# DLRM embedding lookups, pairwise interactions and a three-layer top MLP

A Trainium2 kernel in raw Bass, and a series of changes to it. Each change is traced through the code, then its result is given.

The kernel handles 2048 samples as eight pairs of 128-row tiles. Ten small tables stay in SBUF, split into two parts, and are looked up by one-hot matmuls; sixteen tables are gathered by GpSimd into `rows` and transposed by PE, and table `X` is gathered in pair 0 and looked up after that. ScalarE and VectorE move the four `emb_ps` banks into `embT`, PE forms per-sample Gram blocks, VectorE unpacks them into `z`, and the MLP of one pair runs during the next pair. A tail after the loop runs the last pair's MLP, its first two layers through the `emb_ps` banks. Every cross-engine order is a counting semaphore such as `emb_filled`, `s_looked`, `mlp_filled`, `tail_filled`, `tail_act` or `tail_dve`.

## The inputs

The reference program's inputs, by name, type and shape:

~~~text
dense_ctx: float32 [2048, 16]
ids: int32 [2048, 27]
tbl_0: float32 [1000, 128]
tbl_1: float32 [1250, 128]
tbl_2: float32 [1000, 128]
tbl_3: float32 [1000, 128]
tbl_4: float32 [1250, 128]
tbl_5: float32 [1250, 128]
tbl_6: float32 [125000, 128]
tbl_7: float32 [12500, 128]
tbl_8: float32 [1250, 128]
tbl_9: float32 [12500, 128]
tbl_10: float32 [1250, 128]
tbl_11: float32 [1250, 128]
tbl_12: float32 [1250, 128]
tbl_13: float32 [1250, 128]
tbl_14: float32 [1250, 128]
tbl_15: float32 [12500, 128]
tbl_16: float32 [1000, 128]
tbl_17: float32 [12500, 128]
tbl_18: float32 [1000, 128]
tbl_19: float32 [12500, 128]
tbl_20: float32 [1000, 128]
tbl_21: float32 [1250, 128]
tbl_22: float32 [12500, 128]
tbl_23: float32 [1000, 128]
tbl_24: float32 [1000, 128]
tbl_25: float32 [1000, 128]
tbl_26: float32 [1000, 128]
W_top1: float32 [367, 512]
b_top1: float32 [512]
W_top2: float32 [512, 256]
b_top2: float32 [256]
W_top3: float32 [256, 1]
~~~

## The kernel

This version passes the check below.

~~~python
from contextlib import ExitStack
import numpy as np
import concourse.bass as bass
from concourse import mybir
F32 = mybir.dt.float32
F32R = mybir.dt.float32r
I32 = mybir.dt.int32
ALU = mybir.AluOpType
ACT = mybir.ActivationFunctionType
P = 128
B, NF, D, CTX = 2048, 27, 128, 16
H1, H2 = 512, 256
TILES = 2
PAIRS = B // (TILES * P)
W = TILES * P
SIZES = [1000, 1250, 1000, 1000, 1250, 1250, 125000, 12500, 1250, 12500, 1250, 1250, 1250, 1250,
         1250, 12500, 1000, 12500, 1000, 12500, 1000, 1250, 12500, 1000, 1000, 1000, 1000]
MM_ROWS, CH = 1000, 8
MP = MM_ROWS // CH
NM = 10
MM_TABLES = [f for f in range(NF) if SIZES[f] == MM_ROWS][:NM]
XR, XCH, XHALVES = 1250, 10, 2
XH = XCH // XHALVES
X = SIZES.index(XR)
IDS_TABLES = MM_TABLES + [X]
GATHERED = [f for f in range(NF) if f not in IDS_TABLES]
NG = len(GATHERED)
SLOTS = GATHERED + IDS_TABLES
PARTS = 2
OH = 4
EMB_STAGES = 6
NE = NM + XHALVES
LOOK_TABLES = 2
LOOK = NM // LOOK_TABLES
TR = [range(0, 4), range(4, 8), range(8, 12), range(12, 16)]
NT = len(TR)
XJOB = LOOK
JOBS = LOOK + 1 + TILES * NT
EMB_BANKS = 4
BANK = [k % EMB_BANKS for k in range(JOBS)]
BY_DVE = (LOOK + 1) * [0] + TILES * [0, 1, 0, 1]
DVE_JOBS = sum(BY_DVE)
ACT_JOBS = JOBS - DVE_JOBS
IDS = [range(0, 2), range(2, OH), range(OH, NM + 1)]
CALLS_AFTER = [{3: 6}, {3: 8}]
def ids_part(k):
    return sum(k >= part.stop for part in IDS)
def row_job(t, k):
    return LOOK + 1 + t * NT + k
NJ = NF - 1
Q, G = 4, 32
SHIFTS, RUN = NF // 2, 9
PAIRS_CH = SHIFTS * RUN
KCH = NF // RUN
CTX_CH = [P - PAIRS_CH, CTX - (P - PAIRS_CH), 0]
K1 = [PAIRS_CH + n for n in CTX_CH]
JEXT = NF + SHIFTS
SLOT = NF
COLS = 32
MLP_JOBS = 6
BANKS = 2
TAIL_MOVES = 5
N1, N2 = H1 // P, H2 // P
def first_layer_rows():
    rows = []
    for c in range(KCH):
        for s in range(1, SHIFTS + 1):
            for r in range(RUN):
                i = c * RUN + r
                a, b = sorted((SLOTS[i], SLOTS[(i + s) % NF]))
                rows.append(b * (b - 1) // 2 + a)
        rows += [NF * (NF - 1) // 2 + sum(CTX_CH[:c]) + k for k in range(CTX_CH[c])]
    return rows
def dlrm_tower(nc, ids, ids_mm, ident_in, dense_ctx, tables, W1, b1, W2, b2, W3, out):
    with ExitStack() as ctx:
        def sb(name, shape, dt):
            return ctx.enter_context(nc.sbuf_tensor(name, shape, dt))
        def ps(name, shape):
            return ctx.enter_context(nc.psum_tensor(name, shape, F32))
        def sem(name):
            return ctx.enter_context(nc.semaphore(name))
        def sb_view(tile, first, dims, start=0, count=P):
            full = tile[:]
            pitch = full.ap[0][0]
            return bass.AP(full.tensor, start * pitch + first, [[pitch, count], *dims])
        ident = sb("ident", [P, P], F32)
        row_of = sb("row_of", [P, CH + XCH], F32)
        row_of_i = sb("row_of_i", [P, CH + XCH], I32)
        w1_sb = sb("w1_sb", [P, KCH, H1], F32)
        w2_sb = sb("w2_sb", [P, N1, H2], F32)
        w3_sb = sb("w3_sb", [P, N2], F32)
        b1_sb = sb("b1_sb", [P, N1], F32)
        b2_sb = sb("b2_sb", [P, N2], F32)
        parts = sb("parts", [P, NM, PARTS, CH * D], F32R)
        x_parts = sb("x_parts", [P, PARTS, XCH * D], F32R)
        idx = sb("idx", [P, TILES, NF], I32)
        rows = sb("rows", [P, TILES, NG, D], F32)
        x_rows = sb("x_rows", [P, TILES, D], F32)
        ids_b = sb("ids_b", [P, NM + 1, W], I32)
        onehot = sb("onehot", [P, OH, CH, W], F32R)
        embT = sb("embT", [P, TILES, P * SLOT + COLS - NF], F32)
        turned = sb("turned", [P, JEXT * 32], F32)
        z = sb("z", [P, TILES, KCH, P], F32)
        zT = sb("zT", [P, KCH, W], F32)
        h1 = sb("h1", [P, N1, W], F32)
        h2 = sb("h2", [P, N2, W], F32)
        y = sb("y", [1, W], F32)
        stage = [sb_view(embT, t * (P * SLOT + COLS - NF) + k * CH * D, [[1, CH * D]])
                 for t in range(TILES) for k in range(EMB_STAGES // TILES)] + [
            turned[:, 0:CH * D], sb_view(h1, 0, [[1, CH * D]]),
            sb_view(w1_sb, 0, [[1, CH * D]]), sb_view(w2_sb, 0, [[1, CH * D]])]
        x_stage = turned[:, 0:XCH * D]
        emb_ps = [ps(f"emb_ps{k}", [P, 512]) for k in range(EMB_BANKS)]
        gram_ps = ps("gram_ps", [P, G * COLS])
        mlp_ps = [ps(f"mlp_ps{k}", [P, 512]) for k in range(2)]
        s_const = sem("s_const")
        s_ident = sem("s_ident")
        s_x = sem("s_x")
        s_x_stage = sem("s_x_stage")
        s_x_high = sem("s_x_high")
        s_x_low = sem("s_x_low")
        s_w1 = sem("s_w1")
        s_stage = [sem(f"s_stage{k}") for k in range(NM)]
        s_high = sem("s_high")
        s_low = sem("s_low")
        s_rowi = sem("s_rowi")
        s_row = sem("s_row")
        s_pad = sem("s_pad")
        s_idx = [sem(f"s_idx{t}") for t in range(TILES)]
        s_ids = [sem(f"s_ids{h}") for h in range(len(IDS))]
        s_ctx = sem("s_ctx")
        s_rows = [[sem(f"s_rows{t}_{k}") for k in range(NT)] for t in range(TILES)]
        pool_waited = sem("pool_waited")
        gathers_written = sem("gathers_written")
        sp_waited = sem("sp_waited")
        s_onehot = sem("s_onehot")
        s_looked = sem("s_looked")
        emb_filled = sem("emb_filled")
        emb_act = sem("emb_act")
        emb_dve = sem("emb_dve")
        gram_filled = sem("gram_filled")
        s_turned = sem("s_turned")
        s_ext = sem("s_ext")
        s_z = sem("s_z")
        mlp_filled = sem("mlp_filled")
        mlp_moved = sem("mlp_moved")
        s_out = sem("s_out")
        tail_filled = sem("tail_filled")
        tail_act = sem("tail_act")
        tail_dve = sem("tail_dve")
        def past(eng, s, value):
            if not (isinstance(value, int) and value <= 0):
                eng.wait_ge(s, value)
        def sweep(eng, body):
            body(0, True, False)
            with eng.Fori(1, PAIRS - 1) as p:
                body(p, False, False)
            body(PAIRS - 1, False, True)
        def sweep_alike(eng, body):
            body(0, True)
            with eng.Fori(1, PAIRS) as p:
                body(p, False)
        def wait_moved(eng, p, job):
            by_dve = sum(BY_DVE[:job + 1])
            if BY_DVE[job]:
                eng.wait_ge(emb_dve, p * DVE_JOBS + by_dve)
            else:
                eng.wait_ge(emb_act, p * ACT_JOBS + job + 1 - by_dve)
        def looked(p, k):
            if isinstance(p, int) and p == 0:
                return k + 1
            return p * (LOOK + 1) + k
        def slot_free(eng, p, e):
            if e % LOOK_TABLES:
                eng.wait_ge(emb_filled, p * JOBS + e // LOOK_TABLES + 1)
            else:
                eng.wait_ge(s_looked, looked(p, e // LOOK_TABLES))
        def lookup_views(k):
            pitch = P * SLOT + COLS - NF
            return (sb_view(embT, NG + LOOK_TABLES * k, [[1, LOOK_TABLES], [pitch, TILES], [SLOT, P]]),
                    emb_ps[BANK[k]][:].rearrange("d (f t b) -> d f t b", f=LOOK_TABLES, t=TILES))
        def x_views():
            pitch = P * SLOT + COLS - NF
            return (sb_view(embT, NG + NM, [[pitch, TILES], [SLOT, P]]),
                    emb_ps[BANK[XJOB]][:, 0:W].rearrange("d (t b) -> d t b", t=TILES))
        def row_views(t, k):
            n = len(TR[k])
            return (sb_view(embT, t * (P * SLOT + COLS - NF) + TR[k][0], [[1, n], [SLOT, P]]),
                    emb_ps[BANK[row_job(t, k)]][:, 0:n * P].rearrange("d (f b) -> d f b", f=n))
        def load_in_two(eng, dst, src, landed):
            n = src.shape[0]
            for a, b in ((0, n // 16 * 16), (n // 16 * 16, n)):
                if a < b:
                    eng.dma_start(dst[a:b, :], src[a:b, :]).then_inc(landed, 16)
        block = ctx.enter_context(nc.Block())
        @block.sync
        def _(sp):
            def load_ids(p, h):
                a, b = IDS[h].start, IDS[h].stop
                src = ids_mm[bass.ds(p, 1), a * W:b * W].rearrange("one n -> (one n)")
                sp.dma_start(ids_b[:, a:b, :].rearrange("p f w -> p (f w)"), src.partition_broadcast(P)
                             ).then_inc(s_ids[h], 16)
            def ids_read(p, h):
                if isinstance(p, int) and p == 0:
                    sp.wait_ge(s_onehot, IDS[h].stop if h < 2 else NM)
                else:
                    sp.wait_ge(s_onehot, NM + (p - 1) * NE + (IDS[h].stop if h < 2 else NE))
            def load_idx(p, t):
                sp.dma_start(idx[:, t, :], ids[bass.ts(p * TILES + t, P), :]).then_inc(s_idx[t], 16)
            def load_table(k):
                src = tables[MM_TABLES[k]].rearrange("(p c) d -> p (c d)", c=CH)
                load_in_two(sp, stage[k], src, s_stage[k])
            def store_y(p):
                sp.dma_start(out[bass.ts(p, W), :].rearrange("n o -> o n"), y[:]).then_inc(s_out, 16)
            sp.sem_inc(s_out, 16)
            load_idx(0, 0)
            load_idx(0, 1)
            load_ids(0, 0)
            load_table(0)
            load_table(1)
            load_ids(0, 1)
            load_table(2)
            load_table(3)
            load_ids(0, 2)
            load_table(4)
            sp.dma_start(ident[:], ident_in).then_inc(s_ident, 16)
            for k in range(5, NM):
                load_table(k)
            for h in range(2):
                ids_read(0, h)
                load_ids(1, h)
            sp.wait_ge(s_low, EMB_STAGES + 1)
            load_in_two(sp, x_stage, tables[X].rearrange("(p c) d -> p (c d)", c=XCH), s_x_stage)
            sp.wait_ge(s_low, NM)
            for c in range(KCH):
                at = sum(K1[:c])
                load_in_two(sp, w1_sb[:, c, :], W1[at:at + K1[c], :], s_w1)
            sp.dma_start(w2_sb[:], W2.rearrange("(k p) n -> p k n", p=P)).then_inc(s_const, 16)
            with nc.allow_non_contiguous_dma(reason="short vectors, once"):
                sp.dma_start(w3_sb[:], W3.rearrange("(k p) n -> p (k n)", p=P)).then_inc(s_const, 16)
                sp.dma_start(b1_sb[:], b1.rearrange("(k p) -> p k", p=P)).then_inc(s_const, 16)
                sp.dma_start(b2_sb[:], b2.rearrange("(k p) -> p k", p=P)).then_inc(s_const, 16)
            def body(p, first, last):
                if not last and not first:
                    for h in range(2):
                        ids_read(p, h)
                        load_ids(p + 1, h)
                if first:
                    sp.wait_ge(s_pad, 1)
                past(sp, mlp_filled, (p - 1) * MLP_JOBS + TILES)
                src = dense_ctx[bass.ts(p, W), :].rearrange("(t p) c -> p t c", p=P)
                for c in range(KCH):
                    if CTX_CH[c]:
                        at = sum(CTX_CH[:c])
                        sp.dma_start(z[:, :, c, PAIRS_CH:PAIRS_CH + CTX_CH[c]], src[:, :, at:at + CTX_CH[c]]
                                     ).then_inc(s_ctx, 16)
                if not last:
                    for t in range(TILES):
                        for k in range(NT):
                            sp.wait_ge(s_rows[t][k], (p + 1) * 16 * len(TR[k]))
                            sp.sem_inc(sp_waited, 1)
                        if first:
                            sp.wait_ge(s_x, 16 * TILES)
                        load_idx(p + 1, t)
                        if t == 0:
                            ids_read(p, 2)
                            load_ids(p + 1, 2)
                if not first:
                    sp.wait_ge(mlp_moved, BANKS + p * MLP_JOBS)
                    store_y(p - 1)
            sweep(sp, body)
            sp.wait_ge(tail_act, TAIL_MOVES)
            store_y(PAIRS - 1)
            sp.wait_ge(s_out, (PAIRS + 1) * 16)
        @block.gpsimd
        def _(pool):
            pool.iota(row_of_i[:, 0:CH], [[1, CH]], base=0, channel_multiplier=CH).then_inc(s_rowi, 1)
            pool.iota(row_of_i[:, CH:], [[1, XCH]], base=0, channel_multiplier=XCH).then_inc(s_rowi, 1)
            def one_queued(n):
                past(pool, gathers_written, n - 1)
                pool.sem_inc(pool_waited, 1)
            def keep_step(p, t, k):
                if isinstance(p, int) and p == 0:
                    if t == 0 and k == 3:
                        pool.wait_ge(s_looked, 1)
                    elif t and k == 0:
                        pool.wait_ge(emb_filled, 1)
                    elif t and k == 1:
                        pool.wait_ge(s_looked, 2)
                    elif t:
                        pool.wait_ge(emb_filled, k)
                elif t == 0:
                    if k == 1:
                        pool.wait_ge(emb_filled, (p - 1) * JOBS + row_job(0, NT - 1) + 1)
                    elif k == 2:
                        pool.wait_ge(gram_filled, (p - 1) * TILES + 1)
                    elif k == 3:
                        pool.wait_ge(emb_filled, (p - 1) * JOBS + row_job(1, NT - 1) + 1)
                elif k == 0:
                    pool.wait_ge(gram_filled, p * TILES)
                else:
                    pool.wait_ge(emb_filled, p * JOBS + k)
                pool.sem_inc(pool_waited, 1)
            def body(p, first, last):
                extra = 0 if first else TILES
                for t in range(TILES):
                    pool.wait_ge(s_idx[t], (p + 1) * 16)
                    for k in range(NT):
                        past(pool, emb_filled, (p - 1) * JOBS + row_job(t, k) + 1)
                        pool.sem_inc(pool_waited, 1)
                        keep_step(p, t, k)
                        for n in TR[k]:
                            f = GATHERED[n]
                            one_queued((p * TILES + t) * NG + n + (TILES if first and t else extra))
                            pool.indirect_dma_start(rows[:, t, n, :], None, tables[f],
                                                    bass.IndirectOffsetOnAxis(idx[:, t, f:f + 1], 0),
                                                    engine_sem=gathers_written
                                                    ).then_inc(s_rows[t][k], 16)
                    if first and t == 0:
                        pool.wait_ge(s_idx[1], 16)
                        for t2 in range(TILES):
                            one_queued(NG + t2)
                            pool.indirect_dma_start(x_rows[:, t2, :], None, tables[X],
                                                    bass.IndirectOffsetOnAxis(idx[:, t2, X:X + 1], 0),
                                                    engine_sem=gathers_written
                                                    ).then_inc(s_x, 16)
            sweep(pool, body)
        @block.scalar
        def _(act):
            def split_high(k):
                act.wait_ge(s_stage[k], 32)
                nc.scalar.activation(parts[0:MP, k, 0, :], stage[k][0:MP, :], ACT.Copy).then_inc(s_high, 1)
            def split_x_high():
                act.wait_ge(s_x_stage, 32)
                nc.scalar.activation(x_parts[0:MP, 0, :], x_stage[0:MP, :], ACT.Copy).then_inc(s_x_high, 1)
            def move_lookup(p, k):
                act.wait_ge(emb_filled, p * JOBS + k + 1)
                if isinstance(p, int) and p == 0 and k == 0:
                    act.wait_ge(s_low, EMB_STAGES)
                nc.scalar.activation(*lookup_views(k), ACT.Copy).then_inc(emb_act, 1)
            def move_x(p):
                act.wait_ge(emb_filled, p * JOBS + XJOB + 1)
                nc.scalar.activation(*x_views(), ACT.Copy).then_inc(emb_act, 1)
            def move_rows(p, t, k):
                act.wait_ge(emb_filled, p * JOBS + row_job(t, k) + 1)
                nc.scalar.activation(*row_views(t, k), ACT.Copy).then_inc(emb_act, 1)
            def move_z(p, t):
                act.wait_ge(mlp_filled, p * MLP_JOBS + t + 1)
                nc.scalar.activation(zT[:, :, t * P:(t + 1) * P],
                                     mlp_ps[t][:, 0:KCH * P].rearrange("k (c b) -> k c b", c=KCH),
                                     ACT.Copy).then_inc(mlp_moved, 1)
            def bias_relu(dst, bias, p, job, ns):
                act.wait_ge(mlp_filled, p * MLP_JOBS + job + 1)
                for m, n in enumerate(ns):
                    last = nc.scalar.activation(dst[:, n, :], mlp_ps[job % 2][:, m * W:(m + 1) * W], ACT.Relu,
                                                bias=bias[:, n:n + 1])
                last.then_inc(mlp_moved, 1)
            def move_y(p):
                act.wait_ge(mlp_filled, (p + 1) * MLP_JOBS)
                act.wait_ge(s_out, (p + 1) * 16)
                nc.scalar.activation(y[:], mlp_ps[1][0:1, 0:W], ACT.Copy).then_inc(mlp_moved, 1)
            def tail_relu(dst, bias, t, bank, ns, filled):
                act.wait_ge(tail_filled, filled)
                for n in ns:
                    last = nc.scalar.activation(dst[:, n, t * P:(t + 1) * P], emb_ps[bank][:, n * P:(n + 1) * P],
                                                ACT.Relu, bias=bias[:, n:n + 1])
                last.then_inc(tail_act, 1)
            def layers(p, step):
                if step == 0:
                    move_z(p, 1)
                elif step == 1:
                    act.wait_ge(s_const, 16 * 4)
                    bias_relu(h1, b1_sb, p, 2, (0, 1))
                elif step == 2:
                    bias_relu(h1, b1_sb, p, 3, (2, 3))
                elif step == 3:
                    bias_relu(h2, b2_sb, p, 4, (0, 1))
                else:
                    move_y(p)
            act.sem_inc(mlp_moved, BANKS)
            for k in range(NM):
                split_high(k)
                if k >= NM - 2:
                    move_lookup(0, k - NM + 2)
            def body(p, first):
                for k in range(2 if first else 0, LOOK):
                    move_lookup(p, k)
                    if not first and k == 0:
                        layers(p - 1, 0)
                    if not first and k == 2:
                        layers(p - 1, 1)
                move_x(p)
                for t in range(TILES):
                    for k in range(NT):
                        if not BY_DVE[row_job(t, k)]:
                            move_rows(p, t, k)
                    if not first:
                        layers(p - 1, 2 + t)
                    if first and t == 0:
                        split_x_high()
                if not first:
                    layers(p - 1, 4)
                move_z(p, 0)
            sweep_alike(act, body)
            tail_relu(h1, b1_sb, 0, 0, (0, 1), 1)
            move_z(PAIRS - 1, 1)
            tail_relu(h1, b1_sb, 1, 2, (0, 1), 3)
            tail_relu(h2, b2_sb, 0, 0, range(N2), 5)
            tail_relu(h2, b2_sb, 1, 1, (0,), 6)
            act.wait_ge(tail_filled, 8)
            act.wait_ge(s_out, PAIRS * 16)
            nc.scalar.activation(y[:], mlp_ps[0][0:1, 0:W], ACT.Copy).then_inc(tail_act, 1)
        @block.vector
        def _(dve):
            def split_low(k):
                dve.wait_ge(s_stage[k], 32)
                dve.wait_ge(s_high, k + 1)
                nc.vector.tensor_tensor(parts[0:MP, k, 1, :], stage[k][0:MP, :],
                                        parts[0:MP, k, 0, :].bitcast(F32), ALU.subtract).then_inc(s_low, 1)
            def split_x_low():
                dve.wait_ge(s_x_stage, 32)
                dve.wait_ge(s_x_high, 1)
                nc.vector.tensor_tensor(x_parts[0:MP, 1, :], x_stage[0:MP, :],
                                        x_parts[0:MP, 0, :].bitcast(F32), ALU.subtract).then_inc(s_x_low, 1)
            def make_two(p, k):
                dve.wait_ge(s_ids[ids_part(k)], (p + 1) * 16)
                if k >= OH:
                    slot_free(dve, p, k + 1 - OH)
                elif not (isinstance(p, int) and p == 0):
                    held = NM if isinstance(p, int) and p == 1 else NE
                    slot_free(dve, p - 1, [e for e in range(held) if e % OH == k + 1][-1])
                for c in range(CH):
                    last = nc.vector.tensor_scalar(onehot[:, k % OH:k % OH + LOOK_TABLES, c, :],
                                                   ids_b[:, k:k + LOOK_TABLES, :], row_of[:, c:c + 1], None,
                                                   ALU.is_equal)
                last.then_inc(s_onehot, LOOK_TABLES)
            def make_half(p, h):
                slot_free(dve, p, NM + h - OH)
                for c in range(XH):
                    at = CH + h * XH + c
                    last = nc.vector.tensor_scalar(onehot[:, (NM + h) % OH, c, :], ids_b[:, NM, :],
                                                   row_of[:, at:at + 1], None, ALU.is_equal)
                last.then_inc(s_onehot, 1)
            def move_rows(p, t, k):
                dve.wait_ge(emb_filled, p * JOBS + row_job(t, k) + 1)
                nc.vector.tensor_copy(*row_views(t, k)).then_inc(emb_dve, 1)
            def flip(p, t):
                dve.wait_ge(gram_filled, p * TILES + t + 1)
                past(dve, s_z, p * TILES + t)
                nc.vector.transpose(turned[:, 0:NJ * G], gram_ps[:].rearrange("p (g j) -> p j g", g=G)[:, 0:NJ, :]
                                    ).then_inc(s_turned, 1)
            def fill_z(p, t):
                dve.wait_ge(s_turned, p * TILES + t + 1)
                nc.vector.tensor_copy(turned[:, NF * 32:], turned[:, 0:SHIFTS * 32]).then_inc(s_ext, 1)
                nc.vector.tensor_copy(sb_view(turned, NJ * 32 + NJ - SHIFTS, [[1, SHIFTS]]),
                                      sb_view(turned, (NJ - SHIFTS) * 32 + NJ, [[32, SHIFTS]])
                                      ).then_inc(s_ext, 1)
                dve.wait_ge(s_ext, (p * TILES + t + 1) * 2)
                src = sb_view(turned, 32, [[33 * RUN, KCH], [32, SHIFTS], [33, RUN]])
                dst = z[:, t, :, 0:PAIRS_CH].rearrange("b c (s r) -> b c s r", r=RUN)
                nc.vector.tensor_copy(dst, src).then_inc(s_z, 1)
            def tail_relu(dst, bias, t, bank, ns, filled):
                dve.wait_ge(tail_filled, filled)
                for n in ns:
                    last = nc.vector.tensor_scalar(dst[:, n, t * P:(t + 1) * P], emb_ps[bank][:, n * P:(n + 1) * P],
                                                   bias[:, n:n + 1], 0.0, ALU.add, ALU.max)
                last.then_inc(tail_dve, 1)
            dve.memset(z[:, :, 1:, PAIRS_CH:], 0.0).then_inc(s_pad, 1)
            dve.wait_ge(s_rowi, 2)
            nc.vector.tensor_copy(row_of[:], row_of_i[:]).then_inc(s_row, 1)
            dve.memset(embT[:, :, P * SLOT:], 0.0).then_inc(s_pad, 1)
            dve.wait_ge(s_row, 1)
            make_two(0, 0)
            split_low(0)
            split_low(1)
            make_two(0, 2)
            split_low(2)
            make_two(0, 4)
            split_low(3)
            make_two(0, 6)
            for k in range(4, 8):
                split_low(k)
            make_two(0, 8)
            split_low(8)
            split_low(9)
            def body(p, first, last):
                if not first:
                    flip(p - 1, 1)
                    fill_z(p - 1, 1)
                    for k in range(OH, NM, LOOK_TABLES):
                        make_two(p, k)
                    for h in range(XHALVES):
                        make_half(p, h)
                if not last and not first:
                    make_two(p + 1, 0)
                for t in range(TILES):
                    for k in range(NT):
                        if BY_DVE[row_job(t, k)]:
                            move_rows(p, t, k)
                    if t:
                        fill_z(p, 0)
                    if first and t == 0:
                        split_x_low()
                        dve.wait_ge(s_x_low, 1)
                    if first and t:
                        make_two(p + 1, 0)
                    if not last and not first and t == 0:
                        make_two(p + 1, LOOK_TABLES)
                    if t == 0:
                        flip(p, 0)
                if first:
                    make_two(p + 1, LOOK_TABLES)
            sweep(dve, body)
            flip(PAIRS - 1, 1)
            fill_z(PAIRS - 1, 1)
            tail_relu(h1, b1_sb, 0, 1, (2, 3), 2)
            tail_relu(h1, b1_sb, 1, 3, (2, 3), 4)
            tail_relu(h2, b2_sb, 1, 2, (1,), 7)
        @block.tensor
        def _(pe):
            def bank_free(p, job):
                before = [j for j in range(job) if BANK[j] == BANK[job]]
                if before and not before[-1] < row_job(1, 0) <= job:
                    wait_moved(pe, p, before[-1])
            def lookup(p, k):
                bank_free(p, k)
                for m in range(LOOK_TABLES):
                    f = k * LOOK_TABLES + m
                    if isinstance(p, int) and p == 0:
                        pe.wait_ge(s_high, f + 1)
                        if m == 0:
                            pe.wait_ge(s_onehot, f + LOOK_TABLES)
                    elif m == 0:
                        pe.wait_ge(s_onehot, NM + (p - 1) * NE + f + LOOK_TABLES)
                    for part in range(PARTS):
                        if part and isinstance(p, int) and p == 0:
                            pe.wait_ge(s_low, f + 1)
                        for c in range(CH):
                            last = nc.tensor.matmul(emb_ps[BANK[k]][:, m * W:(m + 1) * W],
                                                    parts[0:MP, f, part, c * D:(c + 1) * D],
                                                    onehot[0:MP, f % OH, c, :],
                                                    start=(c == 0 and part == 0),
                                                    stop=(c == CH - 1 and part == PARTS - 1))
                    last.then_inc(emb_filled if m else s_looked, 1)
            def lookup_x(p):
                bank_free(p, XJOB)
                pe.wait_ge(s_x_low, 1)
                for h in range(XHALVES):
                    pe.wait_ge(s_onehot, NM + (p - 1) * NE + NM + h + 1)
                    for part in range(PARTS):
                        for c in range(XH):
                            at = (h * XH + c) * D
                            last = nc.tensor.matmul(emb_ps[BANK[XJOB]][:, 0:W], x_parts[0:MP, part, at:at + D],
                                                    onehot[0:MP, (NM + h) % OH, c, :],
                                                    start=(h == part == c == 0),
                                                    stop=(h == XHALVES - 1 and part == PARTS - 1 and c == XH - 1))
                    last.then_inc(emb_filled if h == XHALVES - 1 else s_looked, 1)
            def transpose_x():
                bank_free(0, XJOB)
                pe.wait_ge(s_ident, 16)
                pe.wait_ge(s_x, 16 * TILES)
                for t in range(TILES):
                    done = nc.tensor.transpose(emb_ps[BANK[XJOB]][:, t * P:(t + 1) * P], x_rows[:, t, :], ident[:])
                done.then_inc(emb_filled, 1)
            def transpose_rows(p, t, k):
                bank = emb_ps[BANK[row_job(t, k)]]
                bank_free(p, row_job(t, k))
                pe.wait_ge(s_rows[t][k], (p + 1) * 16 * len(TR[k]))
                for m, n in enumerate(TR[k]):
                    done = nc.tensor.transpose(bank[:, m * P:(m + 1) * P], rows[:, t, n, :], ident[:])
                done.then_inc(emb_filled, 1)
            def gram(p, t):
                emb_moved(p, t)
                past(pe, s_turned, p * TILES + t)
                for g in range(G):
                    for q in range(Q):
                        at = (g * Q + q) * SLOT
                        last = nc.tensor.matmul(gram_ps[q * COLS:(q + 1) * COLS, g * COLS:g * COLS + NJ],
                                                embT[:, t, at:at + COLS], embT[:, t, at:at + NJ],
                                                start=True, stop=True)
                last.then_inc(gram_filled, 1)
            def transpose_z(p, t):
                pe.wait_ge(s_z, p * TILES + t + 1)
                pe.wait_ge(s_ctx, (p + 1) * 16 * sum(n > 0 for n in CTX_CH))
                pe.wait_ge(mlp_moved, p * MLP_JOBS + t + 1)
                for c in range(KCH):
                    last = nc.tensor.transpose(mlp_ps[t][:, c * P:(c + 1) * P], z[:, t, c, :], ident[:])
                last.then_inc(mlp_filled, 1)
            def first_layer(p, half, call):
                job, m, c = 2 + half, call // KCH, call % KCH
                if call == 0:
                    pe.wait_ge(mlp_moved, BANKS + p * MLP_JOBS + 2)
                n = 2 * half + m
                done = nc.tensor.matmul(mlp_ps[job % 2][:, m * W:(m + 1) * W],
                                        w1_sb[0:K1[c], c, n * P:(n + 1) * P], zT[0:K1[c], c, :],
                                        start=(c == 0), stop=(c == KCH - 1))
                if call == 2 * KCH - 1:
                    done.then_inc(mlp_filled, 1)
            def first_layer_rest(p, call):
                first_layer(p, 1, call)
            def second_layer(p, call):
                m, n = call // N1, call % N1
                if call == 0:
                    pe.wait_ge(mlp_moved, BANKS + p * MLP_JOBS + 4)
                done = nc.tensor.matmul(mlp_ps[0][:, m * W:(m + 1) * W], w2_sb[:, n, m * P:(m + 1) * P], h1[:, n, :],
                                        start=(n == 0), stop=(n == N1 - 1))
                if call == N2 * N1 - 1:
                    done.then_inc(mlp_filled, 1)
            def third_layer(p):
                pe.wait_ge(mlp_moved, BANKS + p * MLP_JOBS + 5)
                for m in range(N2):
                    done = nc.tensor.matmul(mlp_ps[1][0:1, 0:W], w3_sb[:, m:m + 1], h2[:, m, :],
                                            start=(m == 0), stop=(m == N2 - 1))
                done.then_inc(mlp_filled, 1)
            def emb_moved(p, t):
                done = [row_job(t, k) for k in range(NT)]
                wait_moved(pe, p, max(j for j in done if BY_DVE[j]))
                wait_moved(pe, p, max(j for j in done if not BY_DVE[j]))
            def lookups(p, first):
                for k in range(LOOK):
                    lookup(p, k)
                    if not first and k == 0:
                        transpose_z(p - 1, 1)
                    if not first and k == 2:
                        pe.wait_ge(s_w1, 16 * sum(1 + (n % 16 > 0) for n in K1))
                        pe.wait_ge(s_const, 16 * 4)
                        for call in range(2 * KCH):
                            first_layer(p - 1, 0, call)
                if first:
                    transpose_x()
                else:
                    lookup_x(p)
            def body(p, first):
                lookups(p, first)
                if first:
                    pe.wait_ge(s_ident, 16)
                    pe.wait_ge(s_pad, 2)
                for t in range(TILES):
                    calls = 0
                    for k in range(NT):
                        transpose_rows(p, t, k)
                        for _ in range(0 if first else CALLS_AFTER[t].get(k, 0)):
                            (first_layer_rest, second_layer)[t](p - 1, calls)
                            calls += 1
                    gram(p, t)
                if not first:
                    third_layer(p - 1)
                transpose_z(p, 0)
            def tail_first_layer(t, banks):
                pe.wait_ge(mlp_moved, BANKS + (PAIRS - 1) * MLP_JOBS + t + 1)
                for n in range(N1):
                    for c in range(KCH):
                        done = nc.tensor.matmul(emb_ps[banks[n]][:, n * P:(n + 1) * P],
                                                w1_sb[0:K1[c], c, n * P:(n + 1) * P],
                                                zT[0:K1[c], c, t * P:(t + 1) * P], start=(c == 0), stop=(c == KCH - 1))
                    if n == N1 - 1 or banks[n] != banks[n + 1]:
                        done.then_inc(tail_filled, 1)
            def tail_second_layer(t, banks):
                pe.wait_ge(tail_act, t + 1)
                pe.wait_ge(tail_dve, t + 1)
                for m in range(N2):
                    for n in range(N1):
                        done = nc.tensor.matmul(emb_ps[banks[m]][:, m * P:(m + 1) * P], w2_sb[:, n, m * P:(m + 1) * P],
                                                h1[:, n, t * P:(t + 1) * P], start=(n == 0), stop=(n == N1 - 1))
                    if m == N2 - 1 or banks[m] != banks[m + 1]:
                        done.then_inc(tail_filled, 1)
            def tail_third_layer():
                pe.wait_ge(tail_act, TAIL_MOVES - 1)
                pe.wait_ge(tail_dve, TILES + 1)
                for m in range(N2):
                    done = nc.tensor.matmul(mlp_ps[0][0:1, 0:W], w3_sb[:, m:m + 1], h2[:, m, :],
                                            start=(m == 0), stop=(m == N2 - 1))
                done.then_inc(tail_filled, 1)
            sweep_alike(pe, body)
            tail_first_layer(0, [0, 0, 1, 1])
            transpose_z(PAIRS - 1, 1)
            tail_first_layer(1, [2, 2, 3, 3])
            tail_second_layer(0, [0, 0])
            tail_second_layer(1, [1, 2])
            tail_third_layer()
def kernel(**inputs):
    import concourse.bacc as bacc
    from concourse.bass_utils import run_bass_kernel_spmd
    nc = bacc.Bacc("TRN2", target_bir_lowering=False, num_devices=1)
    arrays = {}
    def give(name, a):
        a = np.ascontiguousarray(a)
        arrays[name] = a
        return nc.dram_tensor(name, a.shape, mybir.dt.from_np(a.dtype), kind="ExternalInput").ap()
    ids_in = np.asarray(inputs["ids"]).reshape(B // P, Q, G, NF).transpose(0, 2, 1, 3).reshape(B, NF)
    ids = give("in_ids", ids_in)
    ids_mm = give("in_ids_mm", ids_in[:, IDS_TABLES].reshape(PAIRS, W, NM + 1).transpose(0, 2, 1)
                  .reshape(PAIRS, (NM + 1) * W))
    ident = give("in_ident", np.eye(P, dtype=np.float32))
    dense_ctx = give("in_dense_ctx", inputs["dense_ctx"])
    tables = [give(f"in_tbl_{f}", inputs[f"tbl_{f}"]) for f in range(NF)]
    W1 = give("in_W_top1", np.asarray(inputs["W_top1"])[first_layer_rows()])
    b1, W2, b2, W3 = (give(f"in_{n}", inputs[n]) for n in ("b_top1", "W_top2", "b_top2", "W_top3"))
    out = nc.dram_tensor("out", (B, 1), F32, kind="ExternalOutput").ap()
    dlrm_tower(nc, ids, ids_mm, ident, dense_ctx, tables, W1, b1, W2, b2, W3, out)
    r = run_bass_kernel_spmd(nc, [arrays], core_ids=[0])
    return r.results[0]["out"]
~~~

## The check

Each version is built for the chip and then run in the instruction-level simulator with its race detector on. The run must end, and the outputs must be finite and agree with the reference within bounds. A version can fail by a data race (a PSUM bank conflict among them), a semaphore race, a deadlock, NaN or inf, wrong values, a read of memory that it has not written, or a refusal by the build. The simulator fills memory that was never written with NaN and refuses most reads of bytes that still belong to an earlier tile.

## Change 1, to the kernel above

~~~diff
--- before.py
+++ after.py
@@ -279,27 +279,30 @@
             def one_queued(n):
                 past(pool, gathers_written, n - 1)
                 pool.sem_inc(pool_waited, 1)
-            def keep_step(p, t, k):
+            def keep_step(p, t, n):
                 if isinstance(p, int) and p == 0:
-                    if t == 0 and k == 3:
-                        pool.wait_ge(s_looked, 1)
-                    elif t and k == 0:
-                        pool.wait_ge(emb_filled, 1)
-                    elif t and k == 1:
-                        pool.wait_ge(s_looked, 2)
-                    elif t:
-                        pool.wait_ge(emb_filled, k)
-                elif t == 0:
-                    if k == 1:
-                        pool.wait_ge(emb_filled, (p - 1) * JOBS + row_job(0, NT - 1) + 1)
-                    elif k == 2:
-                        pool.wait_ge(gram_filled, (p - 1) * TILES + 1)
-                    elif k == 3:
-                        pool.wait_ge(emb_filled, (p - 1) * JOBS + row_job(1, NT - 1) + 1)
-                elif k == 0:
+                    if (t, n) == (0, 8):
+                        pool.wait_ge(s_looked, looked(p, 0))
+                    elif (t, n) == (0, 13):
+                        pool.wait_ge(s_looked, looked(p, 1))
+                    elif (t, n) == (1, 0):
+                        pool.wait_ge(s_looked, looked(p, 2))
+                    elif (t, n) == (1, 5):
+                        pool.wait_ge(s_looked, looked(p, 3))
+                    elif (t, n) == (1, 10):
+                        pool.wait_ge(s_looked, looked(p, 4))
+                    else:
+                        return
+                elif (t, n) == (0, 0):
+                    pool.wait_ge(gram_filled, (p - 1) * TILES + 1)
+                elif (t, n) == (0, 6):
                     pool.wait_ge(gram_filled, p * TILES)
+                elif (t, n) == (0, 15):
+                    pool.wait_ge(s_looked, looked(p, 1))
+                elif (t, n) == (1, 8):
+                    pool.wait_ge(mlp_filled, (p - 1) * MLP_JOBS + 3)
                 else:
-                    pool.wait_ge(emb_filled, p * JOBS + k)
+                    return
                 pool.sem_inc(pool_waited, 1)
             def body(p, first, last):
                 extra = 0 if first else TILES
@@ -308,9 +311,9 @@
                     for k in range(NT):
                         past(pool, emb_filled, (p - 1) * JOBS + row_job(t, k) + 1)
                         pool.sem_inc(pool_waited, 1)
-                        keep_step(p, t, k)
                         for n in TR[k]:
                             f = GATHERED[n]
+                            keep_step(p, t, n)
                             one_queued((p * TILES + t) * NG + n + (TILES if first and t else extra))
                             pool.indirect_dma_start(rows[:, t, n, :], None, tables[f],
                                                     bass.IndirectOffsetOnAxis(idx[:, t, f:f + 1], 0),
~~~

The change rewrites `keep_step` to pace single gathers `n` by `s_looked`, `gram_filled` and `mlp_filled`, returning at all other gathers, and calls it inside the loop over `TR[k]`. Two things are to be checked: whether every count awaited there is reachable without a gather still held behind it, and whether the remaining `emb_filled` wait alone protects `rows` from being overwritten early.

In pair 0 the awaited `s_looked` counts are 1 to 5. Each `lookup(0, k)` adds one on its first table, and PE issues all five lookups before any `transpose_rows`; they read `parts` and `onehot`, never `rows`.

From pair 1, `gram_filled` at `(p - 1) * TILES + 1` and `p * TILES` are the Grams of pair p-1, whose gathers are all issued. Pair 0 gives `s_looked` 5 and each later pair 6, so 6p-1 stands before pair p, and `looked(p, 1)` = 6p+1 comes in `lookup(p, 1)`. `(p - 1) * MLP_JOBS + 3` is `first_layer(p - 1, 0, call)`, which runs after `lookup(p, 2)`. On PE both precede `transpose_rows(p, 0, 0)`, so no held gather stands behind any count.

`rows` is read only by `transpose_rows`, whose `emb_filled` increment rides on its last transpose. The Trainium skill's TensorE page states that matmuls complete in program order. `past(pool, emb_filled, (p - 1) * JOBS + row_job(t, k) + 1)` therefore passes only after pair p-1's four rows were read, and pair 0 has no earlier reader.

Verdict: it passes the check.

Result: the version passed the check.

## Change 2, on top of change 1

~~~diff
--- before.py
+++ after.py
@@ -405,12 +405,12 @@
                     layers(p - 1, 4)
                 move_z(p, 0)
             sweep_alike(act, body)
-            tail_relu(h1, b1_sb, 0, 0, (0, 1), 1)
+            tail_relu(h1, b1_sb, 0, 0, range(N1), 1)
+            tail_relu(h2, b2_sb, 0, 1, range(N2), 2)
             move_z(PAIRS - 1, 1)
             tail_relu(h1, b1_sb, 1, 2, (0, 1), 3)
-            tail_relu(h2, b2_sb, 0, 0, range(N2), 5)
-            tail_relu(h2, b2_sb, 1, 1, (0,), 6)
-            act.wait_ge(tail_filled, 8)
+            tail_relu(h2, b2_sb, 1, 0, (0,), 5)
+            act.wait_ge(tail_filled, 7)
             act.wait_ge(s_out, PAIRS * 16)
             nc.scalar.activation(y[:], mlp_ps[0][0:1, 0:W], ACT.Copy).then_inc(tail_act, 1)
         @block.vector
@@ -516,9 +516,8 @@
             sweep(dve, body)
             flip(PAIRS - 1, 1)
             fill_z(PAIRS - 1, 1)
-            tail_relu(h1, b1_sb, 0, 1, (2, 3), 2)
             tail_relu(h1, b1_sb, 1, 3, (2, 3), 4)
-            tail_relu(h2, b2_sb, 1, 2, (1,), 7)
+            tail_relu(h2, b2_sb, 1, 1, (1,), 6)
         @block.tensor
         def _(pe):
             def bank_free(p, job):
@@ -658,28 +657,32 @@
                                                 zT[0:K1[c], c, t * P:(t + 1) * P], start=(c == 0), stop=(c == KCH - 1))
                     if n == N1 - 1 or banks[n] != banks[n + 1]:
                         done.then_inc(tail_filled, 1)
-            def tail_second_layer(t, banks):
-                pe.wait_ge(tail_act, t + 1)
-                pe.wait_ge(tail_dve, t + 1)
-                for m in range(N2):
-                    for n in range(N1):
-                        done = nc.tensor.matmul(emb_ps[banks[m]][:, m * P:(m + 1) * P], w2_sb[:, n, m * P:(m + 1) * P],
-                                                h1[:, n, t * P:(t + 1) * P], start=(n == 0), stop=(n == N1 - 1))
-                    if m == N2 - 1 or banks[m] != banks[m + 1]:
-                        done.then_inc(tail_filled, 1)
+            def tail_second_layer(t, m, banks, ns):
+                for n in ns:
+                    done = nc.tensor.matmul(emb_ps[banks[m]][:, m * P:(m + 1) * P], w2_sb[:, n, m * P:(m + 1) * P],
+                                            h1[:, n, t * P:(t + 1) * P], start=(n == 0), stop=(n == N1 - 1))
+                if n == N1 - 1 and (m == N2 - 1 or banks[m] != banks[m + 1]):
+                    done.then_inc(tail_filled, 1)
             def tail_third_layer():
                 pe.wait_ge(tail_act, TAIL_MOVES - 1)
-                pe.wait_ge(tail_dve, TILES + 1)
+                pe.wait_ge(tail_dve, 2)
                 for m in range(N2):
                     done = nc.tensor.matmul(mlp_ps[0][0:1, 0:W], w3_sb[:, m:m + 1], h2[:, m, :],
                                             start=(m == 0), stop=(m == N2 - 1))
                 done.then_inc(tail_filled, 1)
             sweep_alike(pe, body)
-            tail_first_layer(0, [0, 0, 1, 1])
+            tail_first_layer(0, [0] * N1)
+            pe.wait_ge(tail_act, 1)
+            for m in range(N2):
+                tail_second_layer(0, m, [1] * N2, range(N1))
             transpose_z(PAIRS - 1, 1)
             tail_first_layer(1, [2, 2, 3, 3])
-            tail_second_layer(0, [0, 0])
-            tail_second_layer(1, [1, 2])
+            pe.wait_ge(tail_act, 3)
+            for m in range(N2):
+                tail_second_layer(1, m, [0, 1], range(0, 2))
+            pe.wait_ge(tail_dve, 1)
+            for m in range(N2):
+                tail_second_layer(1, m, [0, 1], range(2, N1))
             tail_third_layer()
 def kernel(**inputs):
     import concourse.bacc as bacc
~~~

The change reorders the tail so tile 0 finishes its second layer before `transpose_z(PAIRS - 1, 1)`, splits tile 1's second layer around a `tail_dve` wait, and renumbers banks and waits. Two things are to be checked: whether the partial sums in `emb_ps[0]` and `emb_ps[1]` survive that split, and whether the `tail_filled`, `tail_act` and `tail_dve` counts match their producers.

Tile 1's second layer puts `m` = 0 in bank 0, columns 0:128, and `m` = 1 in bank 1, columns 128:256. Each group starts at `n` = 0, adds `n` = 1, then adds `n` = 2 and 3 after `pe.wait_ge(tail_dve, 1)`. The Trainium skill's PSUM page says a starting matmul clears written-bits in its own bank only, and no other start reaches these banks between the halves. Earlier contents were read by `tail_act` 1 (bank 0) and 2 (bank 1), both under the wait for 3. The sums survive.

PE's `tail_filled` runs 1 and 2 for tile 0's layers, 3 and 4 for tile 1's first layer, 5 and 6 for banks 0 and 1, and 7 for the third layer. ScalarE waits for 1, 2, 3, 5, 7 and VectorE for 4, 6, each on the bank just finished. `move_z(PAIRS - 1, 1)` sits in PE's order too. PE's `tail_act` 1 covers tile 0's four `h1` blocks, `tail_act` 3 and `tail_dve` 1 cover tile 1's, and `tail_act` 4 and `tail_dve` 2 cover all of `h2`; writing `y` makes `tail_act` 5, equal to `TAIL_MOVES`.

Verdict: it passes the check.

Result: the version passed the check.

## Change 3, on top of change 2

~~~diff
--- before.py
+++ after.py
@@ -516,8 +516,9 @@
             sweep(dve, body)
             flip(PAIRS - 1, 1)
             fill_z(PAIRS - 1, 1)
+            tail_relu(h1, b1_sb, 0, 1, (2, 3), 2)
             tail_relu(h1, b1_sb, 1, 3, (2, 3), 4)
-            tail_relu(h2, b2_sb, 1, 1, (1,), 6)
+            tail_relu(h2, b2_sb, 1, 2, (1,), 7)
         @block.tensor
         def _(pe):
             def bank_free(p, job):
~~~

The change adds a VectorE tail call on bank 1 for `h1` blocks 2 and 3 of tile 0, and moves the last `h2` call to bank 2 with a `tail_filled` wait of 7. Two things are to be checked: whether each VectorE call reads the bank and columns holding its layer's sums, and whether PE's `tail_dve` waits cover the `h1` and `h2` writes read next.

`tail_second_layer(0, m, [1] * N2, range(N1))` writes tile 0's second layer to bank 1, columns 0:256, and its last matmul makes `tail_filled` 2. Tile 0's first layer is wholly in bank 0. The added `tail_relu(h1, b1_sb, 0, 1, (2, 3), 2)` reads `emb_ps[1]` columns 256:512, which hold no first-layer sums.

ScalarE's `tail_relu(h2, b2_sb, 0, 1, range(N2), 2)` reads columns 0:256 of that bank, released by the same count. Neither engine waits for the other's increment between these calls. The Trainium skill's PSUM page states that two engines in one bank and quadrant collide, reads against reads and disjoint columns included. Both reads span 128 partitions, so `emb_ps[1]` has two unordered readers.

At the second place, `tail_dve` 1 now belongs to the added call, so `pe.wait_ge(tail_dve, 1)` no longer covers tile 1's `h1` blocks. The third layer's wait for 2 misses `h2` block 1, whose call needs `tail_filled` 7 from that very layer. Both lie after `tail_first_layer(1, [2, 2, 3, 3])`, so bank 1 is met first.

Verdict: it fails with a data race.

Result: the version failed with a data race.

~~~text
PsumBankConflict: PSUM bank conflict (core 0): Activation READ(emb_ps1) and the earlier DVE READ(emb_ps1) both use PSUM bank 1, partitions 0-31, and nothing orders them: the earlier instruction is DVE instruction #502 and engine Activation is only synchronized with DVE instructions through #496. Two engines may not access one 2048-byte PSUM bank within the same 32-partition quadrant at the same time, reads included and whether or not their bytes overlap (here partitions 0-127 on DVE and 0-127 on Activation): the bank is one single-ported RAM per partition and the hardware does not arbitrate. On trn2 the NEFF runs to completion and NRT reports TRAINIUM_NC_ERROR_TYPE_PSUM_COLLISION (NRT_EXEC_COMPLETED_WITH_ERR, code 1004), a colliding read can return corrupted data and a colliding Activation or DVE write is mostly dropped; measured for every pairing of a PE write, an Activation read or write and a DVE read or write in one block, clean across quadrants and across banks. Order the two with a semaphore wait, or put them on different banks. (neuron-cc's scheduler fences such pairs, in a pass concourse does not run; Tile serializes the accesses to each PSUM bank.)
[cut]
~~~
